# A change to a kernel

A Trainium2 kernel in raw Bass. Each change is traced through the code before it is run; then its result is given, and at the end why.

## The inputs

From the reference program:

~~~python
kernel_name = 'mk_gnn_ffn_d1_gnn_r32_15f210'
~~~

The reference program's inputs, by name, type and shape:

~~~text
x: float32 [256, 768]
src: int32 [8192]
dst: int32 [8192]
L0_gnn_W1: float32 [768, 6144]
L0_gnn_a_src1: float32 [8, 768]
L0_gnn_a_dst1: float32 [8, 768]
L0_gnn_b1: float32 [6144]
L0_gnn_W2: float32 [6144, 768]
L0_gnn_a_src2: float32 [1, 768]
L0_gnn_a_dst2: float32 [1, 768]
L0_gnn_b2: float32 [768]
L0_ffn_attn_q: float32 [4, 768, 768]
L0_ffn_attn_k: float32 [4, 768, 768]
L0_ffn_attn_v: float32 [4, 768, 768]
L0_ffn_attn_o: float32 [4, 768, 768]
L0_ffn_ffn_wi: float32 [4, 768, 96]
L0_ffn_ffn_wo: float32 [4, 96, 768]
L0_ffn_ln1: float32 [4, 768]
L0_ffn_ln2: float32 [4, 768]
L0_ffn_ln_f: float32 [768]
L0_ffn_rel_emb: float32 [32, 12]
L0_ffn_gate_w: float32 [2, 768, 8]
L0_ffn_moe_w1: float32 [2, 8, 768, 96]
L0_ffn_moe_w2: float32 [2, 8, 96, 768]
~~~

## The kernel

This version passes the check below. Parts that the changes do not touch are left out, as marked.

~~~python
from contextlib import ExitStack, contextmanager
import numpy as np
import concourse.bass as bass
from concourse import mybir
F32 = mybir.dt.float32
F32R = mybir.dt.float32r
BF16 = mybir.dt.bfloat16
I32 = mybir.dt.int32
ALU = mybir.AluOpType
ACT = mybir.ActivationFunctionType
AX = mybir.AxisListType.X
P = 128
N = 256
NB = N // P
D = 768
KC = D // P
HALF = D // 2
SLAB = KC * HALF
E = 8192
EC = E // P
GH = 8
L = 4
H = 12
DK = 64
F = 96
NE = 8
NBUCKET = 32
RING = 4
GNN_SLABS = 4 * GH
PAIR_SLABS = 24
SLABS = GNN_SLABS + L // 2 * PAIR_SLABS + 2
REL = 2 * N - 1
BW = REL - P + 1
MASKED = -1e30
BIG = 3e38
FIRST_POS = (0, 10)
WI_POS = (8, 18)
WO_POS = (9, 23)
WI_WIDTH = (F, F + NE)
W1_POS, W2_POS = 19, 21
AHEAD = 2
POOL_SPLITS = ((7, 10, 11), (17, 20, 21, 22, 24, 25))
LAST_BANKS = (6, 4, 5)
EXPERT_BANK = (2, 1, 3, 0, 1, 2)
PB = 4
class Chain:
    def __init__(self, eng, sem):
        self.eng, self.sem, self.base, self.n = eng, sem, 0, 0
    def link(self, ins):
        self.n += 1
        ins.then_inc(self.sem, 1)
        self.eng.wait_ge(self.sem, self.base + self.n)
    @contextmanager
    def loop(self, start, end, per):
        first = self.base + self.n
        with self.eng.Fori(start, end) as it:
            self.base, self.n = it * per + (first - start * per), 0
            yield it
            assert self.n == per, (self.n, per)
        self.base, self.n = first + (end - start) * per, 0
def build(nc, x, src, dst, slabs, avec, a2, b1c, b2, ln1c, ln2c, lnf, rel, ident_in,
          iota_in, buckets_in, earlier_in, out):
    with ExitStack() as ctx:
        def sb(name, shape, dt=F32):
            return ctx.enter_context(nc.sbuf_tensor(name, shape, dt))
        def sem(name):
            return ctx.enter_context(nc.semaphore(name))
# ... lines 68 to 70 left out
        act_hi = sb("act_hi", [P, KC, N], F32R)
        act_lo = sb("act_lo", [P, KC, N], F32R)
# ... lines 73 to 85 left out
        earlier = sb("earlier", [P, NE, NE])
        holds = sb("holds", [P, H + 1])
        with ExitStack() as gctx:
            def gsb(name, shape, dt=F32):
                return gctx.enter_context(nc.sbuf_tensor(name, shape, dt))
# ... lines 91 to 149 left out
        bank = [ctx.enter_context(nc.psum_tensor(f"bank{b}", [P, 512], F32)) for b in range(8)]
        dist_dram = nc.dram_tensor("dist_dram", (P, H, REL), F32, kind="Internal").ap()
# ... lines 152 to 172 left out
        act_hi_ready = sem("act_hi_ready")
        act_lo_ready = sem("act_lo_ready")
        vec_ready = sem("vec_ready")
        onehot_ready = sem("onehot_ready")
        onehot_used = sem("onehot_used")
# ... lines 178 to 235 left out
        def slab_shape(pos):
            if pos in WI_POS:
                return P, KC * WI_WIDTH[WI_POS.index(pos)]
            if pos in WO_POS:
                return F, D
            return P, SLAB
        def halves(b):
            return bank[b][:, :].rearrange("p (c n) -> p c n", c=2)
        def turned(c):
            return halves(4 + 2 * (c // 3) + c % 3 // 2)[:, c % 3 % 2, :]
        def cols(half):
            return slice(half * HALF, (half + 1) * HALF)
        def pair_round(it, pos):
            return it * (PAIR_SLABS // RING) + (GNN_SLABS // RING + pos // RING + 1)
        def pair_slab(it, pos):
            return it * PAIR_SLABS + (GNN_SLABS + pos)
# ... lines 252 to 262 left out
            def load_pos(it, pos):
                rows, n = slab_shape(pos)
                r = pos % RING
                sp.wait_ge(lo_ready[r], pair_round(it, pos) - 1)
                sp.dma_start(raw[0:rows, r, 0:n], slabs[pair_slab(it, pos), 0:rows, 0:n])\
                    .then_inc(raw_loaded[r], 16)
# ... lines 269 to 277 left out
        def _(pool):
# ... lines 279 to 284 left out
            def power(n):
                pool.wait_ge(rs_ready, n)
                nc.gpsimd.tensor_tensor(rs_out[:, :], rs_in[:, :], minus_half[:, :], ALU.pow)\
                    .then_inc(rstd_ready, 1)
            def head_vectors(i, source):
                pool.dma_start(av[:, :, :], source.partition_broadcast(P)).then_inc(av_loaded, 16)
            def split(r, hi, rows=P, n=SLAB):
                pool.wait_ge(hi_ready, hi)
                nc.gpsimd.tensor_tensor(w_lo[0:rows, r, 0:n], raw[0:rows, r, 0:n],
                                        w_hi[0:rows, r, 0:n].bitcast(F32), ALU.subtract)\
                    .then_inc(lo_ready[r], 1)
            def split_pos(it, pos):
                split(pos % RING, pair_slab(it, pos + 1), *slab_shape(pos))
            power(1)
            head_vectors(0, avec[0])
            pool.wait_ge(dist_ready, 1)
            pool.dma_start(dist_dram.rearrange("p h r -> h p r"),
                           dist[:, :].unsqueeze(1).to_broadcast([H, P, REL])).then_inc(dist_stored, 16)
            pool.wait_ge(alpha_ready, 1)
            head_vectors(1, avec[1])
            with pool.Fori(2, GH) as i:
                pool.wait_ge(alpha_ready, i)
                head_vectors(i, avec[i])
                split(3, i * 4)
            pool.wait_ge(alpha_ready, GH)
            head_vectors(GH, a2)
            split(3, GH * 4)
            power(2)
            pool.wait_ge(agg2_full, 4)
            pool.wait_ge(dist_stored, 16)
            skew = bass.AP(tensor=dist_dram.tensor, offset=dist_dram.offset + P - 1,
                           ap=[[H * REL - 1, P], [REL, H], [1, BW]])
            pool.dma_start(bias[:, :, :], skew).then_inc(bias_loaded, 16)
            pool.dma_start(lnf_sb[:, :], lnf.partition_broadcast(P)).then_inc(bias_loaded, 16)
            power(3)
            with pool.Fori(0, L // 2) as it:
                for par in range(2):
                    for pos in POOL_SPLITS[par][:2]:
# ... lines 323 to 331 left out
        def _(act):
# ... lines 333 to 336 left out
            act.dma_start(earlier[:, :, :], earlier_in.partition_broadcast(P)).then_inc(small_loaded, 16)
            def split(k, r, rows=P, n=SLAB, first=False):
                act.wait_ge(raw_loaded[r], 16 * (k + 1))
                if not first:
                    act.wait_ge(slab_used, k * 4 + (r - 3))
                nc.scalar.activation(w_hi[0:rows, r, 0:n], raw[0:rows, r, 0:n], ACT.Copy)\
                    .then_inc(hi_ready, 1)
            def split_pos(it, pos):
                split(it * (PAIR_SLABS // 4) + (GNN_SLABS // 4 + pos // 4), pos % 4, *slab_shape(pos))
            def act_high(m, half, weight=None):
                act.wait_ge(nxT_full, m * 2 + (half + 1))
                for c in range(3 * half, 3 * half + 3):
                    if weight is None:
                        ins = nc.scalar.activation(act_hi[:, c, :], turned(c), ACT.Copy)
                    else:
                        ins = nc.scalar.activation(act_hi[:, c, :], turned(c), ACT.Copy, scale=weight(c))
                    ins.then_inc(act_hi_ready, 1)
            def h_copy(i, g, slab, buf, b):
                half, tok = divmod(g, 2)
                if tok == 0:
                    act.wait_ge(h_part, i * 2 + (half + 1))
                else:
                    act.wait_ge(slab_used, slab + (half + 1))
                nc.scalar.activation(h_nat[:, buf, tok, cols(half)], bank[b][:, 0:HALF], ACT.Copy)\
                    .then_inc(h_ready, 1)
            def row_spread(i):
                act.wait_ge(alpha_ready, i + 1)
                nc.scalar.activation(srcrow[:, :, :],
                                     alpha[:, 0, :].unsqueeze(2).to_broadcast([P, NB, P]),
                                     ACT.Copy).then_inc(row_ready, 1)
            def graph_exp(i):
                act.wait_ge(gmax_ready, i + 1)
                for b in range(NB):
                    nc.scalar.activation(z_sb[:, b, :], e_sb[:, b, :], ACT.Exp, scale=-1.0,
                                         bias=gmax[:, b:b + 1]).then_inc(gexp_ready, 1)
            def graph_pT(i):
                act.wait_ge(gpT_full, i + 1)
                nc.scalar.activation(gpT[:, :, :], halves(7), ACT.Copy).then_inc(gpT_ready, 1)
            def elu_bias(i, p, banks=(6, 7, 6)):
                act.wait_ge(agg_full, i * 3 + (p + 1))
                if p == 2:
                    act.wait_ge(elu_ready, i * 3 + 1)
                for c in range(2):
                    col = i * KC + (2 * p + c)
                    nc.scalar.activation(elu_y[:, p % 2, c, :], halves(banks[p])[:, c, :], ACT.Identity,
                                         bias=b1_sb[:, bass.ds(col, 1)]).then_inc(y_ready, 1)
            def elu_exp(i, p):
                act.wait_ge(elu_min_ready, i * 3 + (p + 1))
                nc.scalar.activation(elu_m[:, p % 2], elu_m[:, p % 2], ACT.Exp).then_inc(elu_exp_ready, 1)
            def elu_high(i, p, to=hid_hi):
                act.wait_ge(elu_ready, i * 3 + (p + 1))
                nc.scalar.activation(to[:, 2 * p:2 * p + 2, :], elu_g[:, p % 2], ACT.Copy)\
                    .then_inc(hid_hi_ready, 1)
            def elu_all(i, banks=(6, 7, 6), to=hid_hi, between=None):
                elu_bias(i, 0, banks)
                elu_exp(i, 0)
                elu_bias(i, 1, banks)
                elu_exp(i, 1)
                elu_high(i, 0, to)
                if between is not None:
                    between()
                elu_bias(i, 2, banks)
                elu_exp(i, 2)
                elu_high(i, 1, to)
                elu_high(i, 2, to)
            def squares(m, g):
                half, tok = divmod(g, 2)
                act.wait_ge(res_ready, (m - 1) * 4 + (g + 1))
                nc.scalar.activation(v_nat[:, tok, cols(half)], res[:, tok, cols(half)], ACT.Square,
                                     accum_out=ssq4[:, tok, half:half + 1]).then_inc(sq_ready, 1)
            def norm_begin(m, weight):
                squares(m, 0)
                squares(m, 1)
                act_high(m, 0, weight)
                squares(m, 2)
            def norm_end(m, weight, row=None, between=None):
                squares(m, 3)
                act_high(m, 1, weight)
                if row is not None:
                    act.wait_ge(rstd_ready, m + 2)
                    nc.scalar.activation(spread[:, :, :], rs_out[:, :].unsqueeze(2).to_broadcast([P, NB, P]),
                                         ACT.Copy).then_inc(spread_ready, 1)
                    if between is not None:
                        between()
                    act.wait_ge(row2_full, row)
                    nc.scalar.activation(rms_row[:, :], bank[3][:, 0:N], ACT.Copy).then_inc(rms_row_ready, 1)
            def ln1(ly):
                return lambda c: ln1_sb[:, bass.ds(ly * KC + c, 1)]
            def ln2(ly):
                return lambda c: ln2_sb[:, bass.ds(ly * KC + c, 1)]
            act_high(0, 0)
            act_high(0, 1)
            for r in range(3):
                split(0, r, first=True)
            for g in range(3):
                h_copy(0, g, 0, 0, 4 + g % 2)
            split(0, 3, first=True)
            h_copy(0, 3, 0, 0, 5)
            row_spread(0)
            act.wait_ge(count_full, 1)
            for b in range(NB):
                nc.scalar.activation(count[:, b, :], bank[2 + b][:, 0:N], ACT.Copy).then_inc(count_ready, 1)
            act.wait_ge(dist_full, 1)
            nc.scalar.activation(dist[:, :], bank[0][0:H, 0:REL], ACT.Copy).then_inc(dist_ready, 1)
            split(1, 0)
            for g in range(3):
                h_copy(1, g, 2, 1, 4 + g % 2)
            split(1, 1)
            h_copy(1, 3, 2, 1, 5)
            graph_exp(0)
            graph_pT(0)
            with act.Fori(0, (GH - 2) // 2) as it:
                for u in range(2):
                    i = it * 2 + u
                    row_spread(i + 1)
                    elu_all(i)
                    h_copy(i + 2, 0, i * 4 + 4, u, 4)
                    split(i + 1, 2)
                    h_copy(i + 2, 1, i * 4 + 4, u, 5)
                    split(i + 1, 3)
                    h_copy(i + 2, 2, i * 4 + 4, u, 4)
                    graph_exp(i + 1)
                    h_copy(i + 2, 3, i * 4 + 4, u, 5)
                    split(i + 2, 0)
                    split(i + 2, 1)
                    graph_pT(i + 1)
            row_spread(GH - 1)
            graph_exp(GH - 1)
            elu_all(GH - 2, LAST_BANKS, between=lambda: graph_pT(GH - 1))
            split(GH - 1, 2)
            split(GH - 1, 3)
            elu_all(GH - 1, LAST_BANKS, act_hi)
            split_pos(0, 0)
            split_pos(0, 1)
            for g in range(4):
                h_copy(GH, g, GNN_SLABS - 2, 0, g)
            row_spread(GH)
            graph_exp(GH)
            graph_pT(GH)
            norm_begin(1, ln1(0))
            def scores_exp(ly, hd):
                b = hd % PB
                act.wait_ge(max_ready, ly * H + (hd + 1))
                for qb in range(NB):
                    nc.scalar.activation(prob[:, b, qb, :], prob[:, b, qb, :], ACT.Exp, scale=-1.0,
                                         bias=nmax[:, b, qb:qb + 1],
                                         accum_out=psums[:, b, qb:qb + 1]).then_inc(exp_ready, 1)
            def probT_copy(ly, hd):
                act.wait_ge(pT_full, ly * H + (hd + 1))
                if hd >= 2:
                    act.wait_ge(ctx_full, ly * (H // 2) + hd // 2)
                nc.scalar.activation(probT[:, hd % 2], halves(4 + hd % 2), ACT.Copy).then_inc(pT_ready, 1)
            def context_high(ly, j):
                act.wait_ge(ctx_full, ly * (H // 2) + (j + 1))
                nc.scalar.activation(hid_hi[:, j, :], bank[6 + j % 2][:, 0:N], ACT.Copy)\
                    .then_inc(ctx_hi_ready, 1)
# ... lines 493 to 545 left out
                    def expert_gelu(f):
                        act.wait_ge(scaled_ready, it * KC + (f + 1))
                        if f >= 2:
                            act.wait_ge(weighted_ready, it * KC + (f - 1))
                        nc.scalar.activation(gel[:, f % 2, :], scaled[:, f % 2, :], ACT.Gelu)\
                            .then_inc(gelu_ready, 1)
                    def expert_high(f):
                        act.wait_ge(weighted_ready, it * KC + (f + 1))
                        nc.scalar.activation(hid_hi[:, f, :], hidc[:, f % 2, :], ACT.Copy)\
                            .then_inc(m_hi_ready, 1)
# ... lines 556 to 566 left out
        def _(dve):
            own = Chain(dve, dve_step)
            def hold(k):
                nc.vector.memset(holds[:, k:k + 1], 0.0)
            def split(s, r, rows=P, n=SLAB):
                dve.wait_ge(hi_ready, s + 1)
                nc.vector.tensor_tensor(w_lo[0:rows, r, 0:n], raw[0:rows, r, 0:n],
                                        w_hi[0:rows, r, 0:n].bitcast(F32), ALU.subtract)\
                    .then_inc(lo_ready[r], 1)
            def split_pos(it, pos):
                split(pair_slab(it, pos), pos % 4, *slab_shape(pos))
            def act_low(m, half, weight=None):
                for c in range(3 * half, 3 * half + 3):
                    dve.wait_ge(act_hi_ready, m * KC + (3 * half + (3 if c % 3 == 2 else 2)))
                    high = act_hi[:, c, :].bitcast(F32)
                    if weight is None:
                        ins = nc.vector.tensor_tensor(act_lo[:, c, :], turned(c), high, ALU.subtract)
                    else:
                        ins = nc.vector.scalar_tensor_tensor(act_lo[:, c, :], turned(c), weight(c), high,
                                                             ALU.mult, ALU.subtract)
                    ins.then_inc(act_lo_ready, 1)
            def ln1(ly):
                return lambda c: ln1_sb[:, bass.ds(ly * KC + c, 1)]
            def ln2(ly):
                return lambda c: ln2_sb[:, bass.ds(ly * KC + c, 1)]
            def layernorm(t, to, n, done):
                for b in range(NB):
                    ins = nc.vector.bn_aggr(mv[:, b, :], stats[:, b, :, :])
                own.link(ins)
                nc.vector.tensor_scalar(rs_in[:, :], mv[:, :, 1], 1e-5, None, ALU.add).then_inc(rs_ready, 1)
                dve.wait_ge(rstd_ready, n)
                for g in range(4):
                    half, b = divmod(g, 2)
                    nc.vector.tensor_scalar(to[:, b, cols(half)], t[:, b, cols(half)], mv[:, b, 0:1],
                                            rs_out[:, b:b + 1], ALU.subtract, ALU.mult).then_inc(done, 1)
            def alphas(i, buf, half):
                if half == 0:
                    dve.wait_ge(av_loaded, (i + 1) * 16)
                for tok in range(NB):
                    dve.wait_ge(h_ready, i * 4 + (2 * half + tok + 1))
                    hold(2 * half + tok)
                    for v in range(2):
                        ins = nc.vector.tensor_tensor_reduce(
                            out=prod[:, 2 * v + tok, :], in0=h_nat[:, buf, tok, cols(half)],
                            in1=av[:, v, cols(half)], scale=1.0, scalar=0.0, op0=ALU.mult, op1=ALU.add,
                            accum_out=apart[:, 2 * v + tok, half:half + 1])
                own.link(ins)
                if half == 1:
                    nc.vector.tensor_tensor(alpha[:, :, :].rearrange("p v t -> p (v t)"), apart[:, :, 0],
                                            apart[:, :, 1], ALU.add).then_inc(alpha_ready, 1)
            def graph_max(i):
                dve.wait_ge(row_full, i + 1)
                dve.wait_ge(alpha_ready, i + 1)
                if not (isinstance(i, int) and i == 0):
                    dve.wait_ge(gpT_full, i)
                for b in range(NB):
                    ins = nc.vector.tensor_scalar(z_sb[:, b, :], bank[7][:, 0:N], alpha[:, 1, b:b + 1],
                                                  None, ALU.add)
                own.link(ins)
                own.link(nc.vector.scalar_tensor_tensor(e_sb[:, :, :], z_sb[:, :, :], 0.2, z_sb[:, :, :],
                                                        ALU.mult, ALU.max))
                hold(H)
                for b in range(NB):
                    ins = nc.vector.tensor_tensor_reduce(
                        out=e_sb[:, b, :], in0=e_sb[:, b, :], in1=mask[:, b, :], scale=-1.0, scalar=BIG,
                        op0=ALU.add, op1=ALU.min, accum_out=gmax[:, b:b + 1])
                ins.then_inc(gmax_ready, 1)
            def graph_norm(i):
                dve.wait_ge(gexp_ready, i * 2 + 2)
                for b in range(NB):
                    ins = nc.vector.tensor_tensor_reduce(
                        out=e_sb[:, b, :], in0=z_sb[:, b, :], in1=count[:, b, :], scale=1.0, scalar=0.0,
                        op0=ALU.mult, op1=ALU.add, accum_out=gsum[:, b:b + 1])
                own.link(ins)
                own.link(nc.vector.tensor_scalar(gsum[:, :], gsum[:, :], 1e-16, None, ALU.add))
                own.link(nc.vector.reciprocal(grec[:, :], gsum[:, :]))
                for b in range(NB):
                    ins = nc.vector.tensor_scalar(e_sb[:, b, :], e_sb[:, b, :], grec[:, b:b + 1], None,
                                                  ALU.mult)
                ins.then_inc(gp_ready, 1)
            def elu_min(i, p):
                dve.wait_ge(y_ready, i * 6 + (2 * p + 2))
                nc.vector.tensor_scalar(elu_m[:, p % 2], elu_y[:, p % 2], 0.0, None, ALU.min)\
                    .then_inc(elu_min_ready, 1)
            def elu_top(i, p):
                dve.wait_ge(elu_exp_ready, i * 3 + (p + 1))
                nc.vector.scalar_tensor_tensor(elu_g[:, p % 2], elu_m[:, p % 2], -1.0, elu_y[:, p % 2],
                                               ALU.add, ALU.max).then_inc(elu_ready, 1)
            def elu_low(i, p, high=hid_hi, to=hid_lo):
                dve.wait_ge(hid_hi_ready, i * 3 + (p + 1))
                nc.vector.tensor_tensor(to[:, 2 * p:2 * p + 2, :], elu_g[:, p % 2],
                                        high[:, 2 * p:2 * p + 2, :].bitcast(F32), ALU.subtract)\
                    .then_inc(hid_lo_ready, 1)
            def elu_all(i, high=hid_hi, to=hid_lo, between=None):
                elu_min(i, 0)
                if between is not None:
                    between()
                elu_min(i, 1)
                elu_top(i, 0)
                elu_low(i, 0, high, to)
                elu_min(i, 2)
                elu_top(i, 1)
                elu_low(i, 1, high, to)
                elu_top(i, 2)
                elu_low(i, 2, high, to)
            dve.wait_ge(x_loaded, 32)
            for b in range(NB):
                for half in range(2):
                    ins = nc.vector.bn_stats(stats[:, b, half, :], res[:, b, cols(half)])
            own.link(ins)
            layernorm(res, h_nat[:, 0], 1, nx_ready)
            act_low(0, 0)
            act_low(0, 1)
            dve.wait_ge(idx_loaded, 48)
            nc.vector.tensor_copy(idx_f[:, :], idx_i[:, :, :].rearrange("p a c -> p (a c)"))
            own.link(nc.vector.tensor_copy(iota_b[:, :], iota[:, :]))
            split(0, 0)
            split(1, 1)
            def one_hots(c, side):
                for k in range(4):
                    for end in range(2):
                        col = c * 16 + (4 * side + k + EC * end)
                        ins = nc.vector.tensor_scalar(onehot[side][:, k, end, :], iota_b[:, :],
                                                      idx_f[:, bass.ds(col, 1)], None, ALU.is_equal)
                ins.then_inc(onehot_ready, 1)
            one_hots(0, 0)
            one_hots(0, 1)
            split(2, 2)
            one_hots(0, 2)
            one_hots(0, 3)
            split(3, 3)
            for half in range(2):
                alphas(0, 0, half)
            with own.loop(1, EC // 16, 0) as c:
                for side in range(4):
                    dve.wait_ge(onehot_used, c * 4 + (side - 3))
                    one_hots(c, side)
            split(4, 0)
            dve.wait_ge(count_ready, 2)
            own.link(nc.vector.tensor_scalar(mask[:, :, :], count[:, :, :], 0.0, MASKED, ALU.is_equal,
                                             ALU.mult))
            graph_max(0)
            dve.wait_ge(small_loaded, 7 * 16)
            for b in range(NB):
                ins = nc.vector.tensor_tensor(res[:, b, :], res[:, b, :], b2_sb[:, :], ALU.add)
            own.link(ins)
            graph_norm(0)
            for half in range(2):
                alphas(1, 1, half)
            split(5, 1)
            with own.loop(0, (GH - 2) // 2, 2 * (2 + 2 + 3)) as it:
                for u in range(2):
                    i = it * 2 + u
                    elu_all(i)
                    split(i * 4 + 6, 2)
                    graph_max(i + 1)
                    alphas(i + 2, u, 0)
                    graph_norm(i + 1)
                    split(i * 4 + 8, 0)
                    alphas(i + 2, u, 1)
                    split(i * 4 + 9, 1)
            graph_max(GH - 1)
            elu_all(GH - 2, between=lambda: graph_norm(GH - 1))
            split(GNN_SLABS - 2, 2)
            elu_all(GH - 1, act_hi, act_lo)
            split_pos(0, 0)
            split_pos(0, 1)
            for half in range(2):
                alphas(GH, 0, half)
            graph_max(GH)
            graph_norm(GH)
            for g in range(4):
                half, tok = divmod(g, 2)
                dve.wait_ge(agg2_full, g + 1)
                own.link(nc.vector.tensor_tensor(x1[:, tok, cols(half)], bank[g][:, 0:HALF],
                                                 res[:, tok, cols(half)], ALU.add))
                last = nc.vector.bn_stats(stats[:, tok, half, :], x1[:, tok, cols(half)])
            own.link(last)
            layernorm(x1, res, 2, res_ready)
            def rms_start(m):
                dve.wait_ge(sq_ready, m * 4)
                own.link(nc.vector.tensor_tensor(ssq[:, :], ssq4[:, :, 0], ssq4[:, :, 1], ALU.add))
                nc.vector.tensor_scalar(rs_in[:, :], ssq[:, :], 1.0 / D, 1e-6, ALU.mult, ALU.add)\
                    .then_inc(rs_ready, 1)
# ... lines 751 to 764 left out
            def scores_norm(ly, hd):
                b = hd % PB
                dve.wait_ge(exp_ready, ly * (2 * H) + (2 * hd + 2))
                own.link(nc.vector.reciprocal(prec[:, b, :], psums[:, b, :]))
                for qb in range(NB):
                    ins = nc.vector.tensor_scalar(prob[:, b, qb, :], prob[:, b, qb, :],
                                                  prec[:, b, qb:qb + 1], None, ALU.mult)
                ins.then_inc(p_ready, 1)
            def context_low(ly, j):
                dve.wait_ge(ctx_hi_ready, ly * (H // 2) + (j + 1))
                nc.vector.tensor_tensor(hid_lo[:, j, :], bank[6 + j % 2][:, 0:N],
                                        hid_hi[:, j, :].bitcast(F32), ALU.subtract)\
                    .then_inc(ctx_lo_ready, 1)
            def add_blocks(m, weight, announced, scale=False):
                for g, (full, value) in enumerate(announced):
                    half, tok = divmod(g, 2)
# ... lines 781 to 822 left out
            with own.loop(0, L // 2, 2 * dense + 11) as it:
                for par in range(2):
# ... lines 825 to 869 left out
                    nc.vector.scalar_tensor_tensor(base[0:F, :], bank[0][0:F, 0:N], 0.0, rms_row[0:F, :],
                                                   ALU.max, ALU.mult).then_inc(base_ready, 1)
                    dve.wait_ge(base_hi_ready, ly + 1)
                    nc.vector.tensor_tensor(hid_lo[0:F, KC, :], base[0:F, :],
                                            hid_hi[0:F, KC, :].bitcast(F32), ALU.subtract)\
                        .then_inc(base_lo_ready, 1)
                    def expert_scaled(f):
                        if f % 3 < 2:
                            dve.wait_ge(m_part, it * 4 + (f // 3 * 2 + f % 3 + 1))
                        else:
                            dve.wait_ge(slab_used, pair_slab(it, W1_POS + f // 3 + 1))
                        if f >= 2:
                            dve.wait_ge(gelu_ready, it * KC + (f - 1))
                        nc.vector.tensor_tensor(scaled[:, f % 2, :], bank[EXPERT_BANK[f]][:, 0:N], rms_row[:, :],
                                                ALU.mult).then_inc(scaled_ready, 1)
# ... lines 885 to 888 left out
                    def expert_low(f):
                        dve.wait_ge(m_hi_ready, it * KC + (f + 1))
                        nc.vector.tensor_tensor(hid_lo[:, f, :], hidc[:, f % 2, :],
                                                hid_hi[:, f, :].bitcast(F32), ALU.subtract)\
                            .then_inc(m_lo_ready, 1)
# ... lines 894 to 916 left out
        def _(pe):
            def split3(to, a_hi, a_lo, b_hi, b_lo, start, stop):
                nc.tensor.matmul(to, a_hi, b_hi, start=start, stop=False)
                nc.tensor.matmul(to, a_hi, b_lo, start=False, stop=False)
                return nc.tensor.matmul(to, a_lo, b_hi, start=False, stop=stop)
            def part(t, r, c, a, b, width=HALF):
                return t[:, r, c * width + a:c * width + b]
            def by_tokens(g, r, a_hi, a_lo, to, start=True, stop=True, ready=None, chunks=range(KC)):
                tok = slice(g % 2 * P, (g % 2 + 1) * P)
                for c in chunks:
                    if ready is not None:
                        ready(c)
                    last = split3(to, a_hi[:, c, tok], a_lo[:, c, tok],
                                  part(w_hi, r, c, 0, HALF), part(w_lo, r, c, 0, HALF),
                                  start and c == 0, stop and c == KC - 1)
                return last
            def by_features(to, r, a, b, width=HALF, ready=None, chunks=range(KC)):
                for c in chunks:
                    if ready is not None:
                        ready(c)
                    last = split3(to, part(w_hi, r, c, a, b, width), part(w_lo, r, c, a, b, width),
                                  act_hi[:, c, :], act_lo[:, c, :], c == 0, c == KC - 1)
                return last
            def turn_half(m, half, t):
                for c in range(3 * half, 3 * half + 3):
                    for b in range(NB):
                        last = nc.tensor.transpose(turned(c)[:, b * P:(b + 1) * P],
                                                   t[:, b, c * P:(c + 1) * P], ident[:, :])
                last.then_inc(nxT_full, 1)
            def turn_tokens(m, half):
                pe.wait_ge(res_ready, (m - 1) * 4 + (2 * half + 2))
                turn_half(m, half, res)
            def features(i, rnd, r, after_first=None):
                for g in range(4):
                    half, tok = divmod(g, 2)
                    if tok == 0:
                        pe.wait_ge(lo_ready[r + half], rnd)
                    if g >= 2 or not (isinstance(i, int) and i == 0):
                        pe.wait_ge(h_ready, i * 4 + (g - 1))
                    last = by_tokens(g, r + half, act_hi, act_lo, bank[4 + g % 2][:, 0:HALF])
                    last.then_inc(slab_used if tok else h_part, 1)
                    if g == 0 and after_first is not None:
                        after_first()
            def source_row(i, wait_y=True):
                pe.wait_ge(row_ready, i + 1)
                if not wait_y:
                    pe.wait_ge(gpT_ready, i)
                elif not (isinstance(i, int) and i == 0):
                    pe.wait_ge(y_ready, i * 6 - 2)
                for b in range(NB):
                    last = nc.tensor.transpose(bank[7][:, b * P:(b + 1) * P], srcrow[:, b, :], ident[:, :])
                last.then_inc(row_full, 1)
            def turn_weights(i):
                pe.wait_ge(gp_ready, i + 1)
                for s in range(NB):
                    for d in range(NB):
                        last = nc.tensor.transpose(halves(7)[:, s, d * P:(d + 1) * P],
                                                   e_sb[:, d, s * P:(s + 1) * P], ident[:, :])
                last.then_inc(gpT_full, 1)
            def aggregate(i, buf, banks=(6, 7, 6)):
                pe.wait_ge(gpT_ready, i + 1)
                for p in range(3):
                    if p == 2 and banks[2] == 6:
                        pe.wait_ge(y_ready, i * 6 + 2)
                    if isinstance(i, int) and i == GH - 1:
                        pe.wait_ge(y_ready, i * 6 + (2 * p - 4))
                    for c in range(2):
                        for s in range(NB):
                            last = nc.tensor.matmul(halves(banks[p])[:, c, :],
                                                    h_nat[:, buf, s, (2 * p + c) * P:(2 * p + c + 1) * P],
                                                    gpT[:, s, :], start=s == 0, stop=s == NB - 1)
                    last.then_inc(agg_full, 1)
            def second_features(i, rnd, r, last_head=False, between=None, hi=hid_hi, lo=hid_lo):
                for g in range(4):
                    half, tok = divmod(g, 2)
                    if tok == 0:
                        pe.wait_ge(lo_ready[r + half], rnd)
                    ready = (lambda c: pe.wait_ge(hid_lo_ready, i * 3 + (c // 2 + 1))) if g == 0 else None
                    last = by_tokens(g, r + half, hi, lo, bank[g][:, 0:HALF], start=False,
                                     stop=last_head, ready=ready)
                    if tok:
                        last.then_inc(slab_used, 1)
                    elif last_head:
                        last.then_inc(h_part, 1)
                    if g == 1 and between is not None:
                        between()
            pe.wait_ge(pool_const, 1)
            for b in range(NB):
                nc.tensor.matmul(bank[2 + b][:, 0:N], zeros[:, 0:P], zeros[:, 0:N], start=True, stop=False)
            pe.wait_ge(x_loaded, 32)
            for half in range(2):
                pe.wait_ge(nx_ready, 2 * half + 2)
                turn_half(0, half, h_nat[:, 0])
            pe.wait_ge(act_lo_ready, KC)
            features(0, 1, 0)
            with pe.Fori(0, EC // 16) as c:
                for side in range(4):
                    pe.wait_ge(onehot_ready, c * 4 + (side + 1))
                    for k in range(4):
                        for b in range(NB):
                            last = nc.tensor.matmul(bank[2 + b][:, 0:N],
                                                    onehot[side][:, k, 1, b * P:(b + 1) * P],
                                                    onehot[side][:, k, 0, :], start=False, stop=False)
                    last.then_inc(onehot_used, 1)
            for b in range(NB):
                last = nc.tensor.matmul(bank[2 + b][:, 0:N], zeros[:, 0:P], zeros[:, 0:N], start=False, stop=True)
            last.then_inc(count_full, 1)
            pe.wait_ge(small_loaded, 7 * 16)
            nc.tensor.matmul(bank[0][0:H, 0:REL], rel_sb[:, :], buckets[:, :], start=True, stop=True)\
                .then_inc(dist_full, 1)
            features(1, 1, 2, after_first=lambda: source_row(0))
            pe.wait_ge(dist_ready, 1)
            pe.wait_ge(count_ready, 2)
            for b in range(4):
                nc.tensor.matmul(bank[b][:, 0:HALF], zeros[:, 0:P], zeros[:, 0:HALF], start=True, stop=False)
            turn_weights(0)
            with pe.Fori(0, (GH - 2) // 2) as it:
                for u in range(2):
                    i = it * 2 + u
                    aggregate(i, u)
                    features(i + 2, i + 2, 0, after_first=lambda: source_row(i + 1))
                    second_features(i, i + 2, 2, between=lambda: turn_weights(i + 1))
            source_row(GH - 1, wait_y=False)
            aggregate(GH - 2, 0, LAST_BANKS)
            turn_weights(GH - 1)
            aggregate(GH - 1, 1, LAST_BANKS)
            second_features(GH - 2, GH, 0)
            second_features(GH - 1, GH, 2, last_head=True, hi=act_hi, lo=act_lo)
            source_row(GH, wait_y=False)
            turn_weights(GH)
            pe.wait_ge(gpT_ready, GH + 1)
            for g in range(4):
                half, d = divmod(g, 2)
                for s in range(NB):
                    last = nc.tensor.matmul(bank[g][:, 0:HALF], gpT[:, s, d * P:(d + 1) * P],
                                            h_nat[:, 0, s, cols(half)], start=s == 0, stop=s == NB - 1)
                last.then_inc(agg2_full, 1)
            def scores(ly, hd):
                j, b = divmod(hd, 2)
                rows = slice(b * DK, (b + 1) * DK)
                if hd >= 4:
                    pe.wait_ge(max_ready, ly * H + (hd - 3))
                for qb in range(NB):
                    last = nc.tensor.matmul(halves(hd % 4)[:, qb, :],
                                            qT[rows, j, qb * P:(qb + 1) * P], kT[rows, j, :],
                                            start=True, stop=True)
                last.then_inc(s_full, 1)
            def turn_probs(ly, hd):
                pe.wait_ge(p_ready, ly * H + (hd + 1))
                if hd >= 2:
                    pe.wait_ge(pT_ready, ly * H + (hd - 1))
                for kb in range(NB):
                    for qb in range(NB):
                        last = nc.tensor.transpose(halves(4 + hd % 2)[:, kb, qb * P:(qb + 1) * P],
                                                   prob[:, hd % PB, qb, kb * P:(kb + 1) * P], ident[:, :])
                last.then_inc(pT_full, 1)
            def context(ly, j):
                if j >= 2:
                    pe.wait_ge(ctx_lo_ready, ly * (H // 2) + (j - 1))
                for b in range(2):
                    hd = 2 * j + b
                    pe.wait_ge(pT_ready, ly * H + (hd + 1))
                    for kb in range(NB):
                        last = nc.tensor.matmul(bank[6 + j % 2][b * DK:(b + 1) * DK, 0:N],
                                                v_nat[:, kb, hd * DK:(hd + 1) * DK],
                                                probT[:, hd % 2, kb, :], start=kb == 0, stop=kb == NB - 1)
                last.then_inc(ctx_full, 1)
            def row_of_rms(value):
                pe.wait_ge(spread_ready, value)
                for b in range(NB):
                    last = nc.tensor.transpose(bank[3][:, b * P:(b + 1) * P], spread[:, b, :], ident[:, :])
                last.then_inc(row2_full, 1)
            turn_tokens(1, 0)
            with pe.Fori(0, L // 2) as it:
                for par in range(2):
# ... lines 1092 to 1095 left out
                    def low_part(pos):
                        pe.wait_ge(lo_ready[pos % RING], pair_round(it, pos))
                    low = lambda m_: lambda k: pe.wait_ge(act_lo_ready, m_ * KC + (k + 1))
                    low_part(p0)
                    r = p0 % RING
# ... lines 1101 to 1104 left out
                    for n in range(3):
                        last = by_features(bank[n][:, 0:N], r, n * P, (n + 1) * P, chunks=late,
                                           ready=low(m) if n == 0 else None)
                        last.then_inc(slab_used if n == 2 else qk_part, 1)
                        if n == 0:
                            row_of_rms(it * 3 + (par + 1))
                    for n in range(3, 12):
# ... lines 1112 to 1118 left out
                        last = by_features(bank[n % 4][:, 0:N], (p0 + half) % RING, c * P, (c + 1) * P)
                        last.then_inc(slab_used if c == 2 else qk_part, 1)
                    for g in range(4):
                        half, tok = divmod(g, 2)
                        if tok == 0:
                            low_part(p0 + 4 + half)
                        last = by_tokens(g, (p0 + 4 + half) % RING, act_hi, act_lo, bank[4 + g][:, 0:HALF])
                        last.then_inc(slab_used if tok else v_part, 1)
                    pe.wait_ge(qk_ready, ly * 12 + 12)
                    for hd in range(4):
# ... lines 1129 to 1136 left out
                    for g in range(4):
# ... lines 1138 to 1140 left out
                        if g == 3:
                            turn_tokens(m + 1, 0)
                        ready = (lambda k: pe.wait_ge(ctx_lo_ready, ly * KC + (k + 1))) if g == 0 else None
                        last = by_tokens(g, (p0 + 6 + half) % RING, hid_hi, hid_lo, bank[g][:, 0:HALF],
                                         ready=ready)
                        last.then_inc(slab_used if tok else o_part, 1)
                    low_part(WI_POS[par])
                    wi = WI_POS[par] % RING
# ... lines 1149 to 1157 left out
                    if par == 1:
                        row_of_rms(it * 3 + 3)
                        for f in range(KC):
# ... lines 1161 to 1170 left out
                            last = by_features(bank[EXPERT_BANK[f]][:, 0:N], (W1_POS + half) % RING, c * P, (c + 1) * P,
                                               chunks=late if f < 2 else range(KC))
                            last.then_inc(slab_used if c == 2 else m_part, 1)
                            if f == 1:
                                for b in range(NB):
# ... lines 1176 to 1193 left out
                    def base_out(g):
                        half, tok = divmod(g, 2)
                        ts = slice(tok * P, (tok + 1) * P)
                        return split3(bank[g][:, 0:HALF], hid_hi[0:F, KC, ts], hid_lo[0:F, KC, ts],
                                      w_hi[0:F, wo, cols(half)], w_lo[0:F, wo, cols(half)], True, par == 0)
                    if par == 0:
                        for g in range(4):
                            if g == 3:
                                turn_tokens(m + 2, 0)
                            base_out(g).then_inc(slab_used if g == 3 else out_part, 1)
                    else:
                        base_out(0)
                        base_out(1)
                        low_part(W2_POS)
                        for c in range(KC):
                            pe.wait_ge(m_lo_ready, it * KC + (c + 1))
                            for g in range(2):
                                last = by_tokens(g, W2_POS % RING, hid_hi, hid_lo, bank[g][:, 0:HALF],
                                                 start=False, chunks=range(c, c + 1))
                                if c == KC - 1:
                                    last.then_inc(slab_used if g else out_part, 1)
                        pe.wait_ge(scaled_ready, it * KC + KC)
                        base_out(2)
# ... lines 1217 to 1223 left out
def kernel(x, src, dst, **w):
    import concourse.bacc as bacc
    from concourse.bass_utils import run_bass_kernel_spmd
    def columns(t, k=KC):
        t = np.asarray(t)
        return t.reshape(k, P, 2, t.shape[1] // 2).transpose(2, 1, 0, 3).reshape(2, P, -1)
    def g(name):
        return np.asarray(w[name])
    slabs = np.zeros((SLABS, P, SLAB), np.float32)
    at = 0
    def put(t):
        nonlocal at
        slabs[at:at + len(t), :t.shape[1], :t.shape[2]] = t
        at += len(t)
# ... lines 1238 to 1277 left out
    for name, a in arrays.items():
        a = np.ascontiguousarray(a)
        ins[f"in_{name}"] = a
        args.append(nc.dram_tensor(f"in_{name}", a.shape, mybir.dt.from_np(a.dtype),
                                   kind="ExternalInput").ap())
    out = nc.dram_tensor("out", (N, D), F32, kind="ExternalOutput").ap()
# ... lines 1284 to 1286 left out
~~~

## The check

Each version is built for the chip and then run in the instruction-level simulator with its race detector on. The run must end, and the outputs must be finite and agree with the reference within bounds. A version can fail by a data race, a semaphore race, a deadlock, NaN or inf, wrong values, a read of memory that it has not written, or a refusal by the build. The simulator fills memory that was never written with NaN and refuses most reads of bytes that still belong to an earlier tile. The race detector takes semaphore waits and drains, with what follows from them, as order. Queue order serves between TensorE's matmuls and transposes, except in the row-tile case below; on another engine it does not order a compute instruction's write after an earlier compute instruction's read, whatever the distance. It also counts as data races, when nothing orders them, two engines on one PSUM bank and 32-partition quadrant, reads included; two matmuls from different row tiles of one tiling mode into one bank and quadrant; and two Pool instructions in which different Q7 cores both read or both write the same 16 partitions, the cores being counted from each operand's start partition. A wait on an engine's compute instruction covers its earlier compute instructions. Most reads of SBUF or PSUM bytes last written under another tensor's name are refused, padding included.

## Change 1, to the kernel above

~~~diff
--- before.py
+++ after.py
@@ -297,6 +297,8 @@
                 split(pos % RING, pair_slab(it, pos + 1), *slab_shape(pos))
             power(1)
             head_vectors(0, avec[0])
+            for slab in range(1, RING):
+                split(slab, slab + 1)
             pool.wait_ge(dist_ready, 1)
             pool.dma_start(dist_dram.rearrange("p h r -> h p r"),
                            dist[:, :].unsqueeze(1).to_broadcast([H, P, REL])).then_inc(dist_stored, 16)
@@ -424,27 +426,27 @@
                 return lambda c: ln1_sb[:, bass.ds(ly * KC + c, 1)]
             def ln2(ly):
                 return lambda c: ln2_sb[:, bass.ds(ly * KC + c, 1)]
+            split(0, 0, first=True)
             act_high(0, 0)
             act_high(0, 1)
-            for r in range(3):
+            for r in range(1, RING):
                 split(0, r, first=True)
-            for g in range(3):
+            for g in range(4):
                 h_copy(0, g, 0, 0, 4 + g % 2)
-            split(0, 3, first=True)
-            h_copy(0, 3, 0, 0, 5)
             row_spread(0)
             act.wait_ge(count_full, 1)
             for b in range(NB):
                 nc.scalar.activation(count[:, b, :], bank[2 + b][:, 0:N], ACT.Copy).then_inc(count_ready, 1)
             act.wait_ge(dist_full, 1)
             nc.scalar.activation(dist[:, :], bank[0][0:H, 0:REL], ACT.Copy).then_inc(dist_ready, 1)
+            h_copy(1, 0, 2, 1, 4)
+            graph_exp(0)
+            h_copy(1, 1, 2, 1, 5)
             split(1, 0)
-            for g in range(3):
-                h_copy(1, g, 2, 1, 4 + g % 2)
+            h_copy(1, 2, 2, 1, 4)
+            graph_pT(0)
+            h_copy(1, 3, 2, 1, 5)
             split(1, 1)
-            h_copy(1, 3, 2, 1, 5)
-            graph_exp(0)
-            graph_pT(0)
             with act.Fori(0, (GH - 2) // 2) as it:
                 for u in range(2):
                     i = it * 2 + u
@@ -675,13 +677,12 @@
                     ins = nc.vector.bn_stats(stats[:, b, half, :], res[:, b, cols(half)])
             own.link(ins)
             layernorm(res, h_nat[:, 0], 1, nx_ready)
+            split(0, 0)
             act_low(0, 0)
             act_low(0, 1)
             dve.wait_ge(idx_loaded, 48)
             nc.vector.tensor_copy(idx_f[:, :], idx_i[:, :, :].rearrange("p a c -> p (a c)"))
             own.link(nc.vector.tensor_copy(iota_b[:, :], iota[:, :]))
-            split(0, 0)
-            split(1, 1)
             def one_hots(c, side):
                 for k in range(4):
                     for end in range(2):
@@ -689,30 +690,26 @@
                         ins = nc.vector.tensor_scalar(onehot[side][:, k, end, :], iota_b[:, :],
                                                       idx_f[:, bass.ds(col, 1)], None, ALU.is_equal)
                 ins.then_inc(onehot_ready, 1)
-            one_hots(0, 0)
-            one_hots(0, 1)
-            split(2, 2)
-            one_hots(0, 2)
-            one_hots(0, 3)
-            split(3, 3)
-            for half in range(2):
-                alphas(0, 0, half)
+            for side in range(4):
+                one_hots(0, side)
             with own.loop(1, EC // 16, 0) as c:
                 for side in range(4):
                     dve.wait_ge(onehot_used, c * 4 + (side - 3))
                     one_hots(c, side)
-            split(4, 0)
+            for half in range(2):
+                alphas(0, 0, half)
             dve.wait_ge(count_ready, 2)
             own.link(nc.vector.tensor_scalar(mask[:, :, :], count[:, :, :], 0.0, MASKED, ALU.is_equal,
                                              ALU.mult))
             graph_max(0)
+            alphas(1, 1, 0)
+            graph_norm(0)
             dve.wait_ge(small_loaded, 7 * 16)
             for b in range(NB):
                 ins = nc.vector.tensor_tensor(res[:, b, :], res[:, b, :], b2_sb[:, :], ALU.add)
             own.link(ins)
-            graph_norm(0)
-            for half in range(2):
-                alphas(1, 1, half)
+            split(4, 0)
+            alphas(1, 1, 1)
             split(5, 1)
             with own.loop(0, (GH - 2) // 2, 2 * (2 + 2 + 3)) as it:
                 for u in range(2):
@@ -946,17 +943,20 @@
             def turn_tokens(m, half):
                 pe.wait_ge(res_ready, (m - 1) * 4 + (2 * half + 2))
                 turn_half(m, half, res)
-            def features(i, rnd, r, after_first=None):
-                for g in range(4):
+            def features(i, rnd, r, after_first=None, after_third=None, groups=range(4), ready=None):
+                for g in groups:
                     half, tok = divmod(g, 2)
                     if tok == 0:
                         pe.wait_ge(lo_ready[r + half], rnd)
                     if g >= 2 or not (isinstance(i, int) and i == 0):
                         pe.wait_ge(h_ready, i * 4 + (g - 1))
-                    last = by_tokens(g, r + half, act_hi, act_lo, bank[4 + g % 2][:, 0:HALF])
+                    last = by_tokens(g, r + half, act_hi, act_lo, bank[4 + g % 2][:, 0:HALF],
+                                     ready=ready if g == 0 else None)
                     last.then_inc(slab_used if tok else h_part, 1)
                     if g == 0 and after_first is not None:
                         after_first()
+                    if g == 2 and after_third is not None:
+                        after_third()
             def source_row(i, wait_y=True):
                 pe.wait_ge(row_ready, i + 1)
                 if not wait_y:
@@ -1007,29 +1007,32 @@
             for half in range(2):
                 pe.wait_ge(nx_ready, 2 * half + 2)
                 turn_half(0, half, h_nat[:, 0])
-            pe.wait_ge(act_lo_ready, KC)
-            features(0, 1, 0)
-            with pe.Fori(0, EC // 16) as c:
+            def count_edges(c, side):
+                pe.wait_ge(onehot_ready, c * 4 + (side + 1))
+                for k in range(4):
+                    for b in range(NB):
+                        last = nc.tensor.matmul(bank[2 + b][:, 0:N], onehot[side][:, k, 1, b * P:(b + 1) * P],
+                                                onehot[side][:, k, 0, :], start=False, stop=False)
+                last.then_inc(onehot_used, 1)
+            features(0, 1, 0, groups=(0, 1), ready=lambda c: pe.wait_ge(act_lo_ready, max(c + 1, 2)))
+            for side in range(4):
+                count_edges(0, side)
+            features(0, 1, 0, groups=(2, 3))
+            with pe.Fori(1, EC // 16) as c:
                 for side in range(4):
-                    pe.wait_ge(onehot_ready, c * 4 + (side + 1))
-                    for k in range(4):
-                        for b in range(NB):
-                            last = nc.tensor.matmul(bank[2 + b][:, 0:N],
-                                                    onehot[side][:, k, 1, b * P:(b + 1) * P],
-                                                    onehot[side][:, k, 0, :], start=False, stop=False)
-                    last.then_inc(onehot_used, 1)
+                    count_edges(c, side)
             for b in range(NB):
                 last = nc.tensor.matmul(bank[2 + b][:, 0:N], zeros[:, 0:P], zeros[:, 0:N], start=False, stop=True)
             last.then_inc(count_full, 1)
             pe.wait_ge(small_loaded, 7 * 16)
             nc.tensor.matmul(bank[0][0:H, 0:REL], rel_sb[:, :], buckets[:, :], start=True, stop=True)\
                 .then_inc(dist_full, 1)
-            features(1, 1, 2, after_first=lambda: source_row(0))
+            source_row(0)
+            features(1, 1, 2, after_third=lambda: turn_weights(0))
             pe.wait_ge(dist_ready, 1)
             pe.wait_ge(count_ready, 2)
             for b in range(4):
                 nc.tensor.matmul(bank[b][:, 0:HALF], zeros[:, 0:P], zeros[:, 0:HALF], start=True, stop=False)
-            turn_weights(0)
             with pe.Fori(0, (GH - 2) // 2) as it:
                 for u in range(2):
                     i = it * 2 + u
~~~

### Trace

**1. Hunks in diff order.**
- Pool: adds `split(slab, slab + 1)` for slabs 1 to 3 after `head_vectors(0, avec[0])`. It touches `raw`, `w_hi`, `w_lo`, `hi_ready` and `lo_ready[1..3]`.
- ACT: `split(0, 0)` moves first. All four `h_copy(0, g)` follow the splits. For head 1 the order becomes h_copy 0, `graph_exp(0)`, h_copy 1, `split(1, 0)`, h_copy 2, `graph_pT(0)`, h_copy 3, `split(1, 1)`.
- DVE: `split(0, 0)` moves before `act_low`; splits of slabs 1 to 3 are removed. `alphas(0)` moves after the one-hot loop. `alphas(1,1,0)` comes before `graph_norm(0)`. The `b2` add and `split(4,0)` move later.
- PE: `features` gains `groups`, `ready` and `after_third`. `count_edges` is factored out, with chunk 0 between the two feature halves. `source_row(0)` goes before `features(1)`, and `turn_weights(0)` after its g=2.

**2. Pool splits.** `split(r, hi)` gets (1,2), (2,3), (3,4). ACT raises `hi_ready` in the order r=0,1,2,3, giving 1,2,3,4, so the waits are exact. The subtract has the same form as the existing `split(3, i*4)`, is SBUF only, and starts at partition 0 on every operand, so each Q7 core stays on its own 16 partitions. The operands of the three differ in `r`. `hi_ready` has one raiser, ACT, which waited on `raw_loaded[r]`; that carries over to Pool.

**3. Can two engines' increments of `lo_ready` mix?** For r=1, Pool gives 1 and DVE's `split(5, 1)` gives 2. The DVE one waits `hi_ready` 6, from ACT `split(1,1)`, which waits `slab_used` 4+(1-3)=2. PE gives that at g=3 of `features(0)`, after waiting `lo_ready[1]` ≥ 1. For r=2, DVE's slab 6 waits `hi_ready` 7, behind `slab_used` 3, behind `lo_ready[2]` ≥ 1. For r=3 both raisers are now Pool. For r=0 both are DVE: slab 4 needs `hi_ready` 5 behind `slab_used` 1, after PE's wait on `lo_ready[0]`. The same chains order the rewriting of `w_lo` and `w_hi`.

**4. PE starts group 0 early.** The old `pe.wait_ge(act_lo_ready, KC)` becomes `max(c + 1, 2)` per chunk. Group 0 writes bank 4. `turned(0)` and `turned(1)` are in bank 4, `turned(2)` in 5, 3 and 4 in 6, and 5 in 7. Could PE write bank 4 while DVE or ACT reads it? At c=0 the wait is 2: DVE finished chunks 0 and 1, which themselves waited `act_hi_ready` 2. Bank 4 is free. Data for c: `act_lo_ready` c+1 implies `act_hi_ready` of 2,2,3,5,5,6, at least c+1 each. Group 1 writes bank 5, after group 0 has already waited for 6. That closes the `max`.

**5. Groups 2 and 3, and counting.** PE order is g0, g1, `count_edges(0, 0..3)`, g2, g3, then c=1..3. `EC // 16` is 4, so `onehot_used` still ends at 16. DVE's chunk 0 one-hots need only `idx_loaded` and earlier DVE work. DVE at c=1, side 0 waits `onehot_used` 1; at c=3, side 3 waits 12, which PE gives in c=2. In g2 PE waits `lo_ready[1]` 1 (Pool) and `h_ready` 1; in g3, `h_ready` 2. ACT's `h_copy(0,0)` needs `h_part` 1 and `h_copy(0,1)` needs `slab_used` 1, both raised before the counting. No edge goes back to DVE's later work. Banks 2 and 3 keep their opened accumulation, since features use 4 and 5.

**6. `alphas(0)` late.** It waits `av_loaded` 16, loaded by Pool before the new splits, and `h_ready` 1 to 4. ACT `row_spread(0)` waits `alpha_ready` 1, which DVE reaches after its loop. PE meanwhile finishes counting, `count_full`, `dist_full`, and waits `row_ready` 1 in `source_row(0)`. ACT then copies count and dist. Pool gets `dist_ready`, then `alpha_ready` 1, then loads the second vectors. Nothing circular.

`source_row(0)` writes bank 7, last read as `turned(5)`; PE has waited `act_lo_ready` 6.

**7. The interleaved middle, by values.**
- DVE `graph_max(0)` needs `count_ready` 2 and `row_full` 1; it gives `gmax_ready` 1.
- PE `features(1)`: g0 needs `h_ready` 3 and raises `h_part` to 3; g1 needs 4 and raises `slab_used` to 3; g2 needs 5.
- ACT: `h_copy(1,0)` needs `h_part` 3 and gives `h_ready` 5; `graph_exp(0)` needs `gmax_ready` 1; `h_copy(1,1)` needs `slab_used` 3 and gives 6.
- DVE `alphas(1,1,0)` needs `av_loaded` 32 and `h_ready` 6; then `graph_norm(0)` needs `gexp_ready` 2 and gives `gp_ready` 1.
- PE `turn_weights(0)` after g2 takes `gp_ready` 1 and gives `gpT_full` 1; g3 needs `h_ready` 6 and raises `slab_used` to 4.
- ACT `split(1,0)` needs `slab_used` 1; h_copy 2 needs `h_part` 4; `graph_pT(0)` needs `gpT_full` 1; h_copy 3 needs `slab_used` 4.
- DVE `split(4,0)` needs `hi_ready` 5, `alphas(1,1,1)` needs `h_ready` 8, `split(5,1)` needs 6.

Does ACT's stop at `graph_pT(0)` block its own source? `gp_ready` needs `h_ready` 6, given earlier on ACT. Every wait has an earlier supplier; the middle drains.

**8. DVE reuse of scratch.** `alphas(1,1,0)` overwrites `apart[:, :, 0]`, which the earlier add into `alpha` reads. Program order alone would not do; `dve.wait_ge(alpha_ready, i + 1)` in `graph_max(0)` covers that add. `prod` is covered by `own.link(ins)`. The add in `alphas(1,1,1)` rewrites `alpha`: DVE's read of `alpha[:, 1]` was linked, and ACT's read precedes `row_ready`, `row_full`. `graph_norm(0)` rewrites `e_sb` after `gexp_ready`, behind `gmax_ready`. `res += b2` follows many links after layernorm's reads. `holds` columns repeat only after links.

The `Chain` count is the same before the main loop, and the one-hot loop still has `per` 0.

**9. Bank 7 and the move of `turn_weights(0)`.** DVE reads row values from bank 7 in `graph_max(0)`; the link and `gp_ready` order PE's overwrite. ACT reads it in `graph_pT(0)`; `aggregate(0)` waits `gpT_ready` 1 before writing banks 6 and 7. The zeroing matmuls on banks 0 to 3 keep `dist_ready` 1 and `count_ready` 2 in front. In the loop, `features(2)` waits `h_ready` 7 and 8 for banks 4 and 5, which ACT's last copies give.

**10. Left-out lines.** SP's first loads are not printed. The raw loads are gated on `lo_ready` in the printed `load_pos`; the diff changes no per-round count of it. `add_blocks`, `gate_weights`, `kernel` and `scores_max` lie outside the changed region.

**11. Weighing.** No fault was found. The riskiest new access is PE's early write to bank 4 while DVE still works through `act_low`, closed by `max(c + 1, 2)`. Next is the `gp_ready` dependency placed inside `features(1)`, closed by `h_copy(1, 1, 2, 1, 5)` standing before `graph_pT(0)`. The forecast is a pass.

Verdict before the run: it passes the check (chance of passing: 91 in 100).

### Result

The version passed the check.

## Why change 1 passed

A near version failed with a data race:

~~~text
PsumBankConflict: PSUM bank conflict (core 0): PE WRITE(bank4) and the earlier DVE READ(bank4) both use PSUM bank 4, partitions 0-31, and nothing orders them: the earlier instruction is DVE instruction #14 and engine PE is only synchronized with DVE instructions through #13.
Prior Instruction I-1610 : DVE TensorTensor wait:S[act_hi_ready]>=2 out=[dt.float32r@act_lo_set+256:[[1536, 128], [1, 256]]] in=[dt.float32@bank4_set+256:[[512, 128], [1, 256]], dt.float32@act_hi_set+256:[[1536, 128], [1, 256]]] op=AluOpType.subtract  update:S[act_lo_ready]++1
[cut]
~~~

From that version to this one:

~~~diff
--- before.py
+++ after.py
@@ -1015,5 +1015,5 @@
                                                 onehot[side][:, k, 0, :], start=False, stop=False)
                 last.then_inc(onehot_used, 1)
-            features(0, 1, 0, groups=(0, 1), ready=lambda c: pe.wait_ge(act_lo_ready, c + 1))
+            features(0, 1, 0, groups=(0, 1), ready=lambda c: pe.wait_ge(act_lo_ready, max(c + 1, 2)))
             for side in range(4):
                 count_edges(0, side)
~~~

The tightest place is PE's early start of `features(0, 1, 0, groups=(0, 1), ...)`. Group 0 writes bank 4, and `turned(0)` and `turned(1)` both lie in bank 4, where ACT and then DVE read them. The old `pe.wait_ge(act_lo_ready, KC)` waited for all six DVE subtracts. The new wait is per chunk, and `max(c + 1, 2)` makes PE's first matmul wait for two, so both DVE reads of bank 4 are done. ACT's reads are covered as well, because DVE's chunk 0 already waits `act_hi_ready` 2.

The near version waited only `c + 1`, which is 1 at c=0. That is enough for the data of chunk 0 but not for the bank. Its message names the pair: PE's write of bank4 and DVE instruction #14, which reads `bank4_set+256` and writes `act_lo_set+256`, that is chunk 1. PE was synchronized only through #13. The columns overlap here (group 0 writes 0 to 383, chunk 1 is read at 256 to 511), and other columns of the bank would not have helped: the rule, in the check and in the Trainium skill's PSUM page, goes by bank and 32-partition quadrant, reads included.

Bank 5 needs no such floor, since group 1 follows group 0's wait for 6 at c=5. The moved `turn_weights(0)` also drains, because `h_copy(1, 1, 2, 1, 5)` supplies `h_ready` 6 before ACT stops in `graph_pT(0)`.

The trace in hindsight. The forecast was right. Step 4 decided it: it mapped `turned(0)` and `turned(1)` to bank 4, asked whether PE could write there while DVE or ACT still reads, and closed that with the floor of 2; the near version's message confirms exactly that hazard. Recounts agree: `act_hi_ready` waits of 2,2,3,5,5,6; `onehot_used` 1 at c=1 side 0, 12 at c=3 side 3, 16 at the end; `h_part` 3 and `slab_used` 3 and 4 in `features(1)`. The pass settles, for the simulator, the middle's order in step 7 and the split of `lo_ready` raisers in step 3. Step 10 rested on left-out lines for SP's first loads; the pass shows no fault there. Running on a chip: not run.

To carry over. When one wait for all chunks becomes a wait per chunk, check not only that the chunk's data is ready but that every other engine's read of the PSUM bank about to be written is done, since several chunks can share one bank.
